# A change to a kernel

A Trainium2 kernel in Tile for eight cores. Each change is traced through the code before it is run; then its result is given, and at the end why.

## The inputs

From the reference program:

~~~python
kernel_name = 'mk_seq_postln_d1_jaxref_r8_83b021'
~~~

The reference program's inputs, by name, type and shape, before any split over the cores:

~~~text
L0_attn_embeddings: bfloat16 [8, 512, 128]
L0_attn_W_Q: bfloat16 [128, 128]
L0_attn_W_K: bfloat16 [128, 128]
L0_attn_W_V: bfloat16 [128, 128]
L0_ffn_gate_w: bfloat16 [128, 8]
L0_ffn_gate_b: bfloat16 [8]
L0_ffn_w1: bfloat16 [8, 128, 512]
L0_ffn_b1: bfloat16 [8, 512]
L0_ffn_w2: bfloat16 [8, 512, 128]
L0_ffn_b2: bfloat16 [8, 128]
L0_ffn_ln_g: bfloat16 [128]
L0_ffn_ln_b: bfloat16 [128]
~~~

## The kernel

This version passes the check below.

~~~python
import concourse.bass as bass
import concourse.tile as tile
from concourse import mybir
from concourse.libnrt import (
    PhysicalAddress,
    get_dma_mask_from_physical,
    logical_to_physical_core_id,
)
F32 = mybir.dt.float32
BF16 = mybir.dt.bfloat16
ALU = mybir.AluOpType
ACT = mybir.ActivationFunctionType
AX = mybir.AxisListType
ET = mybir.EngineType
NEG = -1.0e30
EPS = 1e-5
TEMP = 0.9
def input_shard_spec():
    return {"L0_attn_embeddings": (("core_a", "core_b", "hbm"), None, None)}
def _bcast(ap, parts):
    a = ap.unsqueeze(0)
    return a.broadcast_to([parts, *a.shape[1:]])
def kernel(tc, ins, outs):
    nc = tc.nc
    V, S, T, G = nc.vector, nc.scalar, nc.tensor, nc.gpsimd
    emb = ins["L0_attn_embeddings"]
    out = outs[0]
    scale = 1.0 / float(128.0) ** 0.5
    with (
        tc.sbuf_pool(name="const", bufs=1) as cp,
        tc.sbuf_pool(name="work", bufs=4) as wk,
        tc.sbuf_pool(name="hid", bufs=6) as hp,
        tc.psum_pool(name="ps", bufs=1) as ps,
    ):
        uid = [0]
        def bank(n):
            uid[0] += 1
            return ps.tile([128, 512], F32, name=f"b{uid[0]}", offset=2048 * n)
        def bankh(n):
            uid[0] += 1
            return ps.tile([128, 1024], BF16, name=f"b{uid[0]}", offset=2048 * n)
        def big(n):
            uid[0] += 1
            return ps.tile([128, 2, 512], F32, name=f"b{uid[0]}", offset=4096 * n)
        x_sb = cp.tile([128, 4, 128], BF16, name="x_sb")
        wq = cp.tile([128, 128], BF16, name="wq")
        wk_ = cp.tile([128, 128], BF16, name="wk")
        wva = cp.tile([128, 144], BF16, name="wva")
        gw = cp.tile([128, 8], BF16, name="gw")
        gb = cp.tile([128, 8], BF16, name="gb")
        w1 = cp.tile([128, 8, 512], BF16, name="w1")
        w1p = cp.tile([128, 8, 512], BF16, name="w1p")
        w2 = cp.tile([128, 8, 4, 128], BF16, name="w2")
        b2 = cp.tile([128, 2, 128], BF16, name="b2")
        lng = cp.tile([128, 128], BF16, name="lng")
        lnb = cp.tile([128, 128], BF16, name="lnb")
        w1d = ins["L0_ffn_w1"]
        w2d = ins["L0_ffn_w2"]
        def pairs(ap):
            return ap[256:512].rearrange("(i q t) d -> t q i d", i=2, t=2)
        def load_w1(es):
            nc.sync.dma_start(out=w1[:, es], in_=w1d[es].rearrange("e d f -> d e f"))
        def load_w2(es):
            nc.sync.dma_start(out=w2[:, es], in_=w2d[es].rearrange("e (p q) d -> p e q d", q=4))
        S.preload_act_table_set("natural_log_exp_and_others")
        V.memset(b2[:], 0.0)
        x_pr = cp.tile([128, 2, 2, 128], BF16, name="x_pr")
        nc.sync.dma_start(out=x_pr[:], in_=emb[0].rearrange("(a p c) d -> p a c d", a=2, c=2))
        nc.sync.dma_start(out=wq[:], in_=ins["L0_attn_W_Q"][:, :])
        nc.sync.dma_start(out=wk_[:], in_=ins["L0_attn_W_K"][:, :])
        nc.sync.dma_start(out=wva[:, 0:128], in_=ins["L0_attn_W_V"][:, :])
        nc.sync.dma_start(out=gw[:], in_=ins["L0_ffn_gate_w"][:, :])
        nc.sync.dma_start(out=x_sb[:, 0:2], in_=emb[0, 0:256].rearrange("(c p) d -> p c d", p=128))
        load_w1(slice(0, 1))
        row = cp.tile([128, 8, 512], BF16, name="row")
        def load_row(es):
            nc.sync.dma_start(out=row[:, es], in_=_bcast(w1d[es, 127, :], 128))
        load_row(slice(0, 2))
        load_w1(slice(1, 2))
        nc.sync.dma_start(out=gb[:], in_=_bcast(ins["L0_ffn_gate_b"][:], 128))
        nc.sync.dma_start(out=w1p[127:128].rearrange("o e f -> o (e f)"),
                          in_=ins["L0_ffn_b1"][:, :].rearrange("e f -> (e f)").unsqueeze(0))
        load_row(slice(2, 4))
        load_w1(slice(2, 4))
        for t in range(2):
            nc.sync.dma_start(out=x_sb[64 * t:64 * t + 64, 2:4], in_=pairs(emb[0])[t])
        load_w2(slice(0, 2))
        load_row(slice(4, 6))
        load_w1(slice(4, 6))
        load_w2(slice(2, 4))
        load_row(slice(6, 8))
        load_w1(slice(6, 8))
        load_w2(slice(4, 8))
        for k in range(2):
            nc.sync.dma_start(out=b2[8 * k:8 * k + 8, k], in_=ins["L0_ffn_b2"][:, :])
        nc.sync.dma_start(out=lnb[:], in_=_bcast(ins["L0_ffn_ln_b"][:], 128))
        nc.sync.dma_start(out=lng[:], in_=_bcast(ins["L0_ffn_ln_g"][:], 128))
        gath = [cp.tile([64, 7, 2, 128] if c > 1 else [128, 7, 128], BF16, name=f"gath{c}") for c in range(4)]
        groups = [list(range(8))]
        with (
            tc.collective(replica_groups=groups, shared_outs=[g[:] for g in gath], sems=4) as cc,
            tc.manual_schedule(engines={ET.PE, ET.Activation, ET.DVE, ET.Pool}),
        ):
            recv = cc.sems
            negones = cp.tile([128, 128], BF16, name="negones")
            V.memset(negones[:], -1.0)
            ident = cp.tile([128, 128], BF16, name="ident")
            V.memset(ident[:], 0.0)
            dummy = cp.tile([128, 1], F32, name="dummy")
            V.memset(dummy[:], 0.0)
            G.affine_select(out=ident[:], in_=ident[:], compare_op=ALU.not_equal, fill=1.0,
                            base=0, pattern=[[-1, 128]], channel_multiplier=1)
            wide = negones[:].unsqueeze(1).broadcast_to([128, 2, 128])
            wt = bank(7)
            def warm(k, wt=wt):
                for _ in range(k):
                    T.matmul(wt[:, 0:256].rearrange("p (a b) -> p a b", b=128), negones[:], wide)
            warm(8)
            maskq = cp.tile([128, 128], BF16, name="maskq")
            V.memset(maskq[:], 0.0)
            G.affine_select(out=maskq[:], in_=maskq[:], compare_op=ALU.is_ge, fill=NEG,
                            base=0, pattern=[[-1, 128]], channel_multiplier=1)
            maskp = cp.tile([128, 128], BF16, name="maskp")
            V.memset(maskp[:], 0.0)
            for t in range(2):
                G.affine_select(out=maskp[64 * t:64 * t + 64], in_=maskp[64 * t:64 * t + 64],
                                compare_op=ALU.is_ge, fill=NEG, base=t, pattern=[[-1, 128]], channel_multiplier=2)
            epst = cp.tile([128, 1], F32, name="epst")
            V.memset(epst[:], EPS)
            pbs = cp.tile([128, 2, 128], BF16, name="pbs")
            V.memset(pbs[:], 0.0)
            ones = cp.tile([128, 128], BF16, name="ones")
            V.memset(ones[:], 1.0)
            mhalf = cp.tile([128, 1], F32, name="mhalf")
            V.memset(mhalf[:], -0.5)
            va = cp.tile([128, 4, 137], BF16, name="va")
            V.memset(va[:, :, 136:137], 1.0)
            x1b = cp.tile([128, 4, 128], BF16, name="x1b")
            V.memset(x1b[:, :, 127:128], 1.0)
            tieb = cp.tile([128, 8], F32, name="tieb")
            for e in range(8):
                V.memset(tieb[:, e:e + 1], -1e-6 * e)
            xt = cp.tile([128, 512], BF16, name="xt")
            qt = cp.tile([128, 512], BF16, name="qt")
            kt = cp.tile([128, 512], BF16, name="kt")
            xt_ps = [bankh(0), bankh(1)]
            for a in range(2):
                for b in range(2):
                    T.transpose(xt_ps[a][:, b * 128:(b + 1) * 128], x_pr[:, a, b, :], ident[:])
            for i in range(2):
                S.copy(xt[:, i * 128:(i + 1) * 128].rearrange("d (p c) -> d p c", c=2),
                       xt_ps[0][:, 0:256].rearrange("d (c i p) -> d i p c", c=2, i=2)[:, i])
            V.tensor_copy(xt[:, 256:512].rearrange("d (p c) -> d p c", c=2),
                          xt_ps[1][:, 0:256].rearrange("d (c p) -> d p c", c=2))
            xtp = cp.tile([128, 256], BF16, name="xtp")
            V.tensor_copy(xtp[:].rearrange("d (i t q) -> d i t q", i=2, t=2),
                          xt_ps[1][:, 0:256].rearrange("d (t i q) -> d i t q", t=2, i=2))
            warm(1)
            for i in range(2):
                hs = slice(i * 128, (i + 1) * 128)
                q_ps, k_ps = bank(2 + 2 * i), bank(3 + 2 * i)
                T.matmul(q_ps[:, 0:128], wq[:], xt[:, hs])
                T.matmul(k_ps[:, 0:128], wk_[:], xt[:, hs])
                S.activation(qt[:, hs], q_ps[:, 0:128], ACT.Copy, scale=scale)
                V.tensor_copy(kt[:, hs], k_ps[:, 0:128])
            wvt_ps = bankh(6)
            T.transpose(wvt_ps[:, 0:128], wva[:, 0:128], ident[:])
            wvt = cp.tile([128, 128], BF16, name="wvt")
            S.copy(wvt[:], wvt_ps[:, 0:128])
            G.tensor_copy(wva[:, 136:144], gw[:])
            q2_ps = bank(0)
            T.matmul(q2_ps[:, 0:256], wq[:], xtp[:])
            S.activation(qt[:, 256:512], q2_ps[:, 0:256], ACT.Copy, scale=scale)
            csgb = cp.tile([128, 16], F32, name="csgb")
            def sm():
                sm_ps = bank(6)
                T.matmul(sm_ps[:, 0:8], wvt[:], gw[:])
                T.matmul(sm_ps[:, 8:16], ones[:], gw[:])
                S.copy(wva[:, 128:136], sm_ps[:, 0:8])
                S.copy(csgb[:, 0:8], sm_ps[:, 8:16])
            def k_hi():
                k2_ps = bank(1)
                T.matmul(k2_ps[:, 0:256], wk_[:], xt[:, 256:512])
                V.tensor_copy(kt[:, 256:512], k2_ps[:, 0:256])
            xe = cp.tile([128, 4, 136], F32, name="xe")
            G.tensor_copy(xe[:, 0:2, 0:128], x_sb[:, 0:2])
            sp = [None] * 4
            nm = [wk.tile([128, 1], F32, name="nm") for _ in range(4)]
            pq = [wk.tile([128, 512], BF16, name="pq") for _ in range(4)]
            pt = [wk.tile([128, 512], BF16, name="pt") for _ in range(4)]
            def s_mm(i, n):
                k = (i + 1) * 128
                sp[i] = bank(n)[:, 0:k]
                q = qt[:, i * 128:(i + 1) * 128]
                mask = (maskp if i > 1 else maskq)[:]
                if i == 0:
                    T.matmul(sp[i], ident[:], mask, start=True, stop=False)
                T.matmul(sp[i], q, kt[:, 0:k], start=(i > 0), stop=(i == 0))
                if i:
                    T.matmul(sp[i][:, k - 128:k], ident[:], mask, start=False, stop=True)
                if i == 3:
                    return lambda: V.tensor_reduce(nm[i][:], sp[i], AX.X, ALU.max, negate=True)
                V.tensor_reduce(nm[i][:], sp[i], AX.X, ALU.max, negate=True)
            def exps(i):
                S.activation(pq[i][:, 0:(i + 1) * 128], sp[i], ACT.Exp, bias=nm[i][:])
            def p_t(i, n):
                tp = bankh(n)
                for j in range(i + 1):
                    js = slice(j * 128, (j + 1) * 128)
                    T.transpose(tp[:, js], pq[i][:, js], ident[:])
                return lambda copy: copy(pt[i][:, 0:(i + 1) * 128], tp[:, 0:(i + 1) * 128])
            w1q = w1p[:].rearrange("d e (p q) -> d e q p", q=4)
            s_mm(0, 2)
            k_hi()
            sm()
            s_mm(1, 3)
            exps(0)
            def sub(e, eng=G):
                eng.tensor_tensor(w1p[0:127, e, :], w1[0:127, e, :], row[0:127, e, :], ALU.subtract)
            sub(0)
            def vproj(a):
                v_ps = bank(6 + a)
                for b in range(2):
                    c = 2 * a + b
                    T.matmul(v_ps[:, b * 144:b * 144 + 144], xt[:, c * 128:(c + 1) * 128], wva[:])
                if a:
                    for b in range(2):
                        T.matmul(v_ps[:, 288 + 8 * b:296 + 8 * b], xtp[:, b * 128:(b + 1) * 128], wva[:, 136:144])
                v3 = v_ps[:, 0:288].rearrange("p (b n) -> p b n", b=2)
                yield
                S.copy(va[:, 2 * a:2 * a + 2, 0:136], v3[:, :, 0:136])
                if a == 0:
                    S.copy(xe[:, 0:2, 128:136], v3[:, :, 136:144])
                else:
                    S.copy(xe[:, 2:4, 128:136], v_ps[:, 288:304].rearrange("p (b n) -> p b n", b=2))
                yield
            v0, v1 = vproj(0), vproj(1)
            next(v0), next(v0)
            exps(1)
            cp0 = p_t(0, 0)
            cp0(V.tensor_copy)
            s_mm(2, 4)
            s_tail = s_mm(3, 5)
            y = cp.tile([128, 4, 136], F32, name="y")
            mv = cp.tile([128, 4, 2], F32, name="mv")
            rstd = cp.tile([128, 4], F32, name="rstd")
            x1T = cp.tile([128, 4, 128], BF16, name="x1T")
            logit = cp.tile([128, 4, 8], F32, name="logit")
            m8 = cp.tile([128, 4, 8], F32, name="m8")
            p = cp.tile([128, 4, 8], F32, name="p")
            acc = cp.tile([128, 4, 128], F32, name="acc")
            xb = cp.tile([128, 4, 128], F32, name="xb")
            op = [None] * 4
            def pv(i, n):
                op[i] = bank(n)
                for j in range(i + 1):
                    T.matmul(op[i][:, 0:137], pt[i][:, j * 128:(j + 1) * 128], va[:, j, :],
                             start=(j == 0), stop=(j == i))
            def ln1(i):
                V.scalar_tensor_tensor(y[:, i, :], xe[:, i, :], op[i][:, 136:137], op[i][:, 0:136],
                                       ALU.mult, ALU.add)
                er2 = wk.tile([128, 1], F32, name="er2")
                V.tensor_scalar(er2[:], op[i][:, 136:137], EPS, op[i][:, 136:137], ALU.mult, ALU.mult)
                yield
                bs = wk.tile([128, 6], F32, name="bs")
                V.bn_stats(bs[:], y[:, i, 0:128])
                yield
                V.bn_aggr(mv[:, i, :], bs[:])
                yield
                ve = wk.tile([128, 1], F32, name="ve")
                if i == 0:
                    S.activation(ve[:], mv[:, i, 1:2], ACT.Ln, bias=er2[:])
                    S.activation(rstd[:, i:i + 1], ve[:], ACT.Exp, scale=-0.5)
                else:
                    V.tensor_scalar(ve[:], mv[:, i, 1:2], er2[:], None, ALU.add)
                    G.tensor_tensor(rstd[:, i:i + 1], ve[:], mhalf[:], ALU.pow)
                yield
                V.tensor_scalar(x1b[:, i, 0:127], y[:, i, 0:127], mv[:, i, 0:1], rstd[:, i:i + 1],
                                ALU.subtract, ALU.mult)
                yield
            x1tp = {}
            def x1t_copy(i, copy):
                copy(x1T[:, i, :], x1tp[i][:, 0:128])
            def x1t_mm(i, n, copy):
                x1tp[i] = tp = bankh(n)
                T.transpose(tp[:, 0:128], x1b[:, i, :], ident[:])
                if copy is not None:
                    x1t_copy(i, copy)
            def gate(a, n0, n1):
                t2 = slice(2 * a, 2 * a + 2)
                sh = [128, 2, 8]
                cs = csgb[:, 0:8].unsqueeze(1).broadcast_to(sh)
                gbb = csgb[:, 8:16].unsqueeze(1).broadcast_to(sh)
                lg = logit[:, t2, :]
                V.tensor_tensor(lg, cs, mv[:, t2, 0:1].broadcast_to(sh), ALU.mult)
                yield
                V.tensor_tensor(lg, y[:, t2, 128:136], lg, ALU.subtract)
                yield
                V.tensor_tensor(lg, lg, rstd[:, t2].unsqueeze(2).broadcast_to(sh), ALU.mult)
                yield
                V.tensor_tensor(lg, lg, gbb, ALU.add)
                yield
                for i in (2 * a, 2 * a + 1):
                    V.max(m8[:, i, :], logit[:, i, :])
                yield
                nb = wk.tile([128, 2], F32, name="nb")
                V.tensor_tensor(nb[:], m8[:, t2, 0], m8[:, t2, 1], ALU.add)
                kp = wk.tile(sh, F32, name="kp")
                V.tensor_tensor(kp[:], lg, m8[:, t2, 1:2].broadcast_to(sh), ALU.is_ge)
                yield
                z = wk.tile(sh, F32, name="z")
                V.scalar_tensor_tensor(z[:], lg, 2.0, nb[:].unsqueeze(2).broadcast_to(sh), ALU.mult, ALU.subtract)
                if a:
                    yield
                th = wk.tile(sh, F32, name="th")
                S.activation(th[:], z[:], ACT.Tanh, scale=0.5 / TEMP)
                yield
                V.tensor_scalar(th[:], th[:], 0.5, 0.5, ALU.mult, ALU.add)
                yield
                V.tensor_tensor(p[:, t2, :], kp[:], th[:], ALU.mult)
                pb = pbs[:, a, :]
                V.tensor_tensor(pb[:, 0:16].rearrange("p (a e) -> p a e", a=2), kp[:], th[:], ALU.mult)
                yield
                tp = bankh(n0)
                T.transpose(tp[:, 0:128], pb, ident[:])
                pT = wk.tile([128, 128], BF16, name="pT")
                (V.tensor_copy if a == 0 else S.copy)(pT[:], tp[:, 0:128])
                yield
                bp = bank(n1)
                T.matmul(bp[:, 0:256], pT[:], b2[:].rearrange("k a d -> k (a d)"))
                bpv = bp[:, 0:256].rearrange("p (a d) -> p a d", a=2)
                if a == 0:
                    V.tensor_tensor(acc[:, t2, :], bpv, acc[:, t2, :], ALU.add)
                else:
                    S.copy(acc[:, t2, :], bpv)
                yield
            def resid(i):
                G.tensor_scalar(xb[:, i, :], y[:, i, 0:128], mv[:, i, 0:1], rstd[:, i:i + 1], ALU.subtract, ALU.mult)
                G.tensor_tensor(xb[:, i, :], xb[:, i, :], lnb[:], ALU.add)
            w1q = w1p[:].rearrange("d e (p q) -> d e q p", q=4)
            hps, hsb = {}, {}
            def ffn1(i, a, n, bs=(0, 1)):
                for b in bs:
                    h_ps = bank(2 * n + b)
                    for f in range(4):
                        T.matmul(h_ps[:, f * 128:(f + 1) * 128], w1q[:, 2 * a + b, f, :], x1T[:, i, :])
                    h = hp.tile([128, 512], BF16, name="h")
                    S.activation(h[:], h_ps[:], ACT.Gelu)
                    hsb[i, a, b] = h
            yb = {}
            def ffn2(i, a, n, n2=None):
                y_ps = bank(n)
                yb[i, a] = ys = [y_ps[:, 0:128], y_ps[:, 128:256] if n2 is None else bank(n2)[:, 0:128]]
                for b in range(2):
                    e = 2 * a + b
                    h = hsb[i, a, b]
                    for f in range(4):
                        T.matmul(ys[b], h[:, f * 128:(f + 1) * 128], w2[:, e, f, :],
                                 start=(f == 0), stop=(f == 3))
            acc2 = cp.tile([128, 128], F32, name="acc2")
            zs = [cp.tile([128, 128], F32, name=f"z{k}") for k in range(2)]
            def combine(i, a, g=None):
                for b in range(2):
                    e = 2 * a + b
                    if i == 3 and a > 1 and b:
                        S.activation(zs[a - 2][:], yb[i, a][b], ACT.Copy, scale=p[:, i, e:e + 1])
                        G.tensor_tensor(acc2[:], acc2[:], zs[a - 2][:], ALU.add)
                        continue
                    dst = acc2[:] if i == 3 and b else acc[:, i, :]
                    if (e == 0 and i < 2) or (e == 1 and i == 3):
                        V.tensor_scalar(dst, yb[i, a][b], p[:, i, e:e + 1], None, ALU.mult)
                    else:
                        V.scalar_tensor_tensor(dst, yb[i, a][b], p[:, i, e:e + 1], dst, ALU.mult, ALU.add)
                    if b == 0 and g is not None:
                        go(g)
            def moments(src):
                bs = wk.tile([128, 6], F32, name="bs")
                V.bn_stats(bs[:], src)
                yield
                uid[0] += 1
                mv2 = cp.tile([128, 2], F32, name=f"mv2_{uid[0]}")
                V.bn_aggr(mv2[:], bs[:])
                yield
                return mv2
            def rsqrt(mv2):
                ve = wk.tile([128, 1], F32, name="ve")
                G.tensor_scalar(ve[:], mv2[:, 1:2], EPS, None, ALU.add)
                rs2 = wk.tile([128, 1], F32, name="rs2")
                G.tensor_tensor(rs2[:], ve[:], mhalf[:], ALU.pow)
                return rs2
            def finish(i):
                t = wk.tile([128, 128], F32, name="t")
                u = wk.tile([128, 128], F32, name="u")
                res = wk.tile([128, 128], BF16, name="res")
                if i < 3:
                    mv2 = yield from moments(acc[:, i, :])
                    rs2 = rsqrt(mv2)
                    V.scalar_tensor_tensor(u[:], acc[:, i, :], mv2[:, 0:1], lng[:], ALU.subtract, ALU.mult)
                    yield
                    V.scalar_tensor_tensor(t[:], u[:], rs2[:], xb[:, i, :], ALU.mult, ALU.add)
                    yield
                    mv3 = yield from moments(t[:])
                    rs3 = rsqrt(mv3)
                    yield
                    (V if i == 0 else G).tensor_scalar(res[:], t[:], mv3[:, 0:1], rs3[:], ALU.subtract, ALU.mult)
                else:
                    mv2 = yield from moments(acc[:, i, :])
                    sg = wk.tile([128, 1], F32, name="sg")
                    S.activation(sg[:], mv2[:, 1:2], ACT.Sqrt, bias=epst[:])
                    V.scalar_tensor_tensor(u[:], acc[:, i, :], mv2[:, 0:1], lng[:], ALU.subtract, ALU.mult)
                    e2 = wk.tile([128, 1], F32, name="e2")
                    V.tensor_scalar(e2[:], mv2[:, 1:2], EPS, EPS, ALU.add, ALU.mult)
                    V.scalar_tensor_tensor(t[:], xb[:, i, :], sg[:], u[:], ALU.mult, ALU.add)
                    mv3 = yield from moments(t[:])
                    sg3 = wk.tile([128, 1], F32, name="sg3")
                    S.activation(sg3[:], mv3[:, 1:2], ACT.Sqrt, bias=e2[:])
                    rs3 = wk.tile([128, 1], F32, name="rs3")
                    V.reciprocal(rs3[:], sg3[:])
                    V.tensor_scalar(res[:], t[:], mv3[:, 0:1], rs3[:], ALU.subtract, ALU.mult)
                if i == 1:
                    yield
                ts = slice(i * 128, (i + 1) * 128)
                for arm in tc.SwitchCoreId([ET.Pool, ET.SP], n=256):
                    rank = arm.logical % 8
                    base = arm.logical - rank
                    if rank:
                        dst = logical_to_physical_core_id(base, arm.node_id_4)
                        pa = PhysicalAddress.from_phys(dst, node_id=arm.node_id_4)
                        moves = [(gath[i][:, rank - 1], res[:])]
                        if i > 1:
                            moves = [(gath[i][:, rank - 1, t], res[64 * t:64 * t + 64]) for t in range(2)]
                        for dst_ap, src_ap in moves:
                            cc.remote_dma(
                                dst_ap, src_ap, remote_sem=recv[i], pid=pa.pnc, routing_id=pa.rid,
                                dma_engine_mask=get_dma_mask_from_physical(arm.pa.phys, dst),
                            )
                    else:
                        cc.wait_entry_barrier(synchronizes=[gath[i][:]])
                        if i > 1:
                            nc.sync.dma_start(out=pairs(out[0])[:, :, i - 2], in_=res[:])
                        else:
                            nc.sync.dma_start(out=out[0, ts], in_=res[:])
                        inc = sum(
                            get_dma_mask_from_physical(
                                logical_to_physical_core_id(base + k, arm.node_id_4), arm.pa.phys
                            ).bit_count()
                            for k in range(1, 8)
                        )
                        cc.wait_inc(recv[i], 2 * inc if i > 1 else inc, acquire=[gath[i][:]])
                        if i > 1:
                            nc.sync.dma_start(out=out[1:8, ts].rearrange("r (q t) d -> q r (t d)", t=2),
                                              in_=gath[i][:].rearrange("q r t d -> q r (t d)"))
                        else:
                            nc.sync.dma_start(out=out[1:8, ts].rearrange("r p d -> p r d"), in_=gath[i][:])
                yield
            def run(*gens):
                live = list(gens)
                while live:
                    for g in list(live):
                        if next(g, g) is g:
                            live.remove(g)
            def some(queue, k):
                while queue and k:
                    if next(queue[0], queue) is queue:
                        queue.pop(0)
                    else:
                        k -= 1
            L = [ln1(i) for i in range(4)]
            def go(g, k=1):
                for _ in range(k):
                    next(g, None)
            def once(*fns):
                for f in fns:
                    f()
                yield
            pv(0, 6)
            cp1 = p_t(1, 1)
            go(L[0])
            exps(2)
            cp1(S.copy)
            next(v1)
            go(L[0], 3)
            s_tail()
            go(L[0])
            pv(1, 3)
            cp2 = p_t(2, 4)
            exps(3)
            S.preload_act_table(ACT.Gelu)
            x1t_mm(0, 2, None)
            go(L[1])
            x1t_copy(0, V.tensor_copy)
            go(L[1], 3)
            G.tensor_tensor(csgb[:, 8:16], gb[:], tieb[:], ALU.add)
            G.tensor_copy(xe[:, 2:4, 0:128], x_sb[:, 2:4])
            sub(1, V)
            cp3 = p_t(3, 5)
            ffn1(0, 0, 0)
            next(v1)
            cp2(S.copy)
            pv(2, 6)
            cp3(S.copy)
            g0, g1 = gate(0, 4, 4), gate(1, 4, 4)
            go(L[1])
            x1t_mm(1, 3, None)
            go(g0, 2)
            pv(3, 7)
            go(g0)
            x1t_copy(1, V.tensor_copy)
            sub(2, V)
            ffn1(1, 0, 1)
            for e in range(3, 6):
                sub(e)
            go(g0)
            go(L[2])
            go(g0)
            go(L[3])
            go(g0, 2)
            ffn1(0, 1, 0)
            go(L[2])
            go(L[3])
            go(L[2])
            go(L[3])
            go(L[2])
            go(g0)
            go(L[3])
            ffn2(0, 0, 5)
            go(g1)
            go(g0)
            go(g1)
            combine(0, 0)
            ffn1(1, 1, 1)
            ffn2(1, 0, 6)
            go(L[2])
            combine(1, 0, g1)
            go(g1)
            sub(6)
            ffn1(0, 2, 0)
            ffn2(0, 1, 7)
            go(g0)
            sub(7, V)
            ffn1(1, 2, 1)
            ffn2(1, 1, 5)
            x1t_mm(2, 4, None)
            combine(0, 1, once(lambda: go(L[3]), lambda: x1t_copy(2, V.tensor_copy)))
            go(g1)
            combine(1, 1, g1)
            go(g1)
            ffn1(0, 3, 0)
            go(g1)
            ffn2(0, 2, 6)
            go(g0)
            combine(0, 2, g1)
            ffn1(1, 3, 1)
            ffn2(1, 2, 7)
            x1t_mm(3, 4, V.tensor_copy)
            combine(1, 2, g1)
            for i in range(4):
                resid(i)
            F = [finish(i) for i in range(4)]
            ffn1(2, 0, 0)
            ffn2(0, 3, 5)
            combine(0, 3)
            ffn1(2, 1, 1)
            go(g1)
            ffn2(1, 3, 6)
            go(F[0])
            combine(1, 3, F[0])
            ffn1(2, 2, 0)
            go(g1)
            ffn2(2, 0, 7)
            go(F[0])
            go(F[1])
            combine(2, 0, F[1])
            ffn1(2, 3, 1)
            ffn2(2, 1, 5)
            go(F[0])
            go(F[1])
            combine(2, 1, F[0])
            ffn1(3, 0, 0)
            ffn2(2, 2, 6)
            go(F[0])
            go(F[1])
            combine(2, 2, F[1])
            go(F[0])
            ffn1(3, 1, 1)
            ffn2(2, 3, 7)
            go(F[1], 2)
            combine(2, 3, F[0])
            go(F[1])
            ffn1(3, 2, 0)
            ffn2(3, 0, 5)
            go(F[2], 2)
            combine(3, 0, F[2])
            go(F[1])
            ffn1(3, 3, 1)
            ffn2(3, 1, 6)
            combine(3, 1)
            go(F[2])
            ffn2(3, 2, 7, 0)
            combine(3, 2)
            go(F[2])
            ffn2(3, 3, 1, 4)
            combine(3, 3)
            S.activation(dummy[:], dummy[:], ACT.Sqrt)
            go(F[2], 2)
            V.tensor_tensor(acc[:, 3, :], acc[:, 3, :], acc2[:], ALU.add)
            go(F[3])
            go(F[2], 9)
            go(F[3], 20)
~~~

## The check

Each version is built for the chip and then run in the instruction-level simulator with its race detector on. The run must end, and the outputs must be finite and agree with the reference within bounds. A version can fail by a data race, a semaphore race, a deadlock, NaN or inf, wrong values, a read of memory that it has not written, or a refusal by the build. The simulator fills memory that was never written with NaN and refuses most reads of bytes that still belong to an earlier tile. Tile gives a tile its slot at its first write; tiles of one tag take their slots in the order in which the code first writes them, while other ready work may be reordered; a deadlock over slots is found when the kernel is built. The race detector takes semaphore waits and drains, with what follows from them, as order. Queue order serves between TensorE's matmuls and transposes, except in the row-tile case below; on another engine it does not order a compute instruction's write after an earlier compute instruction's read, whatever the distance. It also counts as data races, when nothing orders them, two engines on one PSUM bank and 32-partition quadrant, reads included; two matmuls from different row tiles of one tiling mode into one bank and quadrant; and two Pool instructions in which different Q7 cores both read or both write the same 16 partitions, the cores being counted from each operand's start partition. A wait on an engine's compute instruction covers its earlier compute instructions. Most reads of SBUF or PSUM bytes last written under another tensor's name are refused, padding included.

## Change 1, to the kernel above

~~~diff
--- before.py
+++ after.py
@@ -218,6 +218,7 @@
             def sub(e, eng=G):
                 eng.tensor_tensor(w1p[0:127, e, :], w1[0:127, e, :], row[0:127, e, :], ALU.subtract)
             sub(0)
+            sub(1)
             def vproj(a):
                 v_ps = bank(6 + a)
                 for b in range(2):
@@ -476,46 +477,47 @@
             pv(0, 6)
             cp1 = p_t(1, 1)
             go(L[0])
+            cp1(S.copy)
             exps(2)
-            cp1(S.copy)
             next(v1)
             go(L[0], 3)
             s_tail()
             go(L[0])
             pv(1, 3)
-            cp2 = p_t(2, 4)
+            sub(2)
+            warm(3, bank(0))
             exps(3)
             S.preload_act_table(ACT.Gelu)
             x1t_mm(0, 2, None)
+            cp2 = p_t(2, 4)
             go(L[1])
             x1t_copy(0, V.tensor_copy)
             go(L[1], 3)
+            sub(3, V)
             G.tensor_tensor(csgb[:, 8:16], gb[:], tieb[:], ALU.add)
             G.tensor_copy(xe[:, 2:4, 0:128], x_sb[:, 2:4])
-            sub(1, V)
+            ffn1(0, 0, 0)
             cp3 = p_t(3, 5)
-            ffn1(0, 0, 0)
+            cp2(S.copy)
             next(v1)
-            cp2(S.copy)
+            ffn1(0, 1, 1)
             pv(2, 6)
             cp3(S.copy)
             g0, g1 = gate(0, 4, 4), gate(1, 4, 4)
             go(L[1])
-            x1t_mm(1, 3, None)
+            x1t_mm(1, 4, None)
             go(g0, 2)
             pv(3, 7)
             go(g0)
             x1t_copy(1, V.tensor_copy)
-            sub(2, V)
-            ffn1(1, 0, 1)
-            for e in range(3, 6):
+            ffn1(1, 0, 0)
+            for e in range(4, 6):
                 sub(e)
             go(g0)
             go(L[2])
             go(g0)
             go(L[3])
             go(g0, 2)
-            ffn1(0, 1, 0)
             go(L[2])
             go(L[3])
             go(L[2])
~~~

### Trace

1. The diff, in order.
   - Hunk 1 adds `sub(1)` on Pool, writing `w1p[0:127, 1]`.
   - Hunk 2 moves `cp1(S.copy)` ahead of `exps(2)` (bank 1, `pt[1]`).
   - `cp2 = p_t(2, 4)` moves below `x1t_mm(0, 2, None)` (bank 4).
   - `sub(2)` goes to Pool after `pv(1, 3)`, and `warm(3, bank(0))` is new.
   - `sub(3, V)` is new, and the old `sub(1, V)` and `sub(2, V)` are gone.
   - `ffn1(0, 0, 0)` moves ahead of `cp3`, and `cp2(S.copy)` ahead of `next(v1)`.
   - `ffn1(0, 1, 0)` becomes `ffn1(0, 1, 1)`, much earlier (banks 2 and 3, tag `h`).
   - `x1t_mm(1, 3, None)` becomes `x1t_mm(1, 4, None)` and uses bank 4. `ffn1(1, 0, 1)` becomes `ffn1(1, 0, 0)` (banks 0 and 1).
   - The Pool loop shrinks to `range(4, 6)`.

2. Coverage of the experts in `w1p`. Pool writes 0, 1, 2, then 4 and 5, then 6. VectorE writes 3 and, later, 7. Each index occurs once.
   Are they ready for their readers? `ffn1(0, 0, 0)` reads e = 0, 1 after `sub(0)` and `sub(1)`. `ffn1(0, 1, 1)` reads e = 2, 3 after `sub(2)` and `sub(3, V)`. `ffn1(0, 2, 0)` reads 4 and 5, still after the loop. Partition 127 comes from the `ins["L0_ffn_b1"]` DMA, which no `sub` touches. Every writer precedes its reader in the code, so Tile places a wait.

3. Can the early `sub(1)` and `sub(2)` stall Pool for ever? They need `w1[:, 1]`, `row[:, 0:2]`, `w1[:, 2:4]` and `row[:, 2:4]`, all loaded through `nc.sync` into bufs=1 tiles written by no engine beforehand. Those loads wait on nothing from Pool, so only time is lost.
   Both Pool operations start at partition 0 for inputs and output, so between these two each Q7 core keeps its own 16 partitions and no two cores meet. On VectorE, `sub(3, V)` has two SBUF inputs, both starting in quadrant 0.

4. `cp1(S.copy)` before `exps(2)`. The transposes `p_t(1, 1)` into bank 1 precede it, reading `pq[1]` from `exps(1)`. `exps(2)` reads bank 4 (`sp[2]`) and `nm[2]`, written much earlier. `pv(1, 3)` reads `pt[1]` after `cp1`. This swap closes.

5. `warm(3, bank(0))`. The default argument `wt=wt` is replaced by a new [128, 512] F32 tile in bank 0; `wt[:, 0:256]` is 1 KiB, inside one bank. `negones` and `wide` were written at the start. The last bank 0 tile was `p_t(0, 0)`, read by `cp0(V.tensor_copy)` earlier in the code, and the new tile must wait for its release. Nobody reads the warm result. The next tile there is `h_ps` for `ffn1(0, 0, 0)`, whose four matmuls use the same default start and stop as before and cover 512 columns. Does stale warm data add into it? `first_mm` clears the bank's bits, as the Trainium skill's PSUM page states, and each 128-column slice is one matmul. No accumulation results.

6. Banks by hand through the altered stretch:
   - bank 2: `sp[0]` is read by `exps(0)`; `x1t_mm(0, 2)` writes; `x1t_copy(0, V.tensor_copy)` reads; then `ffn1(0, 1, 1)` b = 0 writes.
   - bank 3: `pv(1, 3)` writes `op[1]`; the first `go(L[1])` reads it for `y` and `er2`, and no later step of `ln1` uses `op`; then `ffn1(0, 1, 1)` b = 1 writes.
   - bank 4: `sp[2]` is read by `exps(2)`; `p_t(2, 4)` writes; `cp2(S.copy)` reads; `x1t_mm(1, 4)` writes; `x1t_copy(1, V.tensor_copy)` reads. `gate(0, 4, 4)` first touches bank 4 at its tenth step, far later.
   - bank 5: `sp[3]` is read by `s_tail` and `exps(3)`; `p_t(3, 5)` writes; `cp3` reads; then `ffn2(0, 0, 5)`.
   - bank 1: `p_t(1)` is read by `cp1`, then `ffn1(0, 0, 0)` b = 1, its Gelu, then `ffn1(1, 0, 0)`.
   - bank 7: v1 is read by its second `next(v1)`, then `pv(3, 7)`.
   In every bank the last reader stands before the next writer, so no read falls on a replaced tile and no release lies ahead.

7. Was bank 3 the reason for the move to bank 4? With `ffn1(0, 1, 1)` in bank 3, `x1t_mm(1, 3)` would only have waited for a Gelu. Either placement is ordered; bank 4 is free after `cp2`.

8. Data for the moved stages. `pv(2, 6)` needs `pt[2]` from `cp2`, and `va[:, 2:4]` from the second `next(v1)`; both precede it. `pv(3, 7)` needs `pt[3]` from `cp3`, also earlier. `ffn1(0, 1, 1)` reads `x1T[:, 0]`, copied earlier. `exps(3)` stays before the Gelu preload, and the moved copies are plain Copy, which the Trainium skill's ScalarE page says is in every set.

9. The tag `h` has bufs=6. Before, `ffn1` ran (0,0), (1,0), (0,1), matching the order of `ffn2`. Now it runs (0,0), (0,1), (1,0): six live tiles.
   - `ffn2(0, 0, 5)` frees two; `ffn1(1, 1, 1)` takes them.
   - `ffn2(1, 0, 6)` frees the fifth and sixth, while (0,1) is still live.
   - `ffn1(0, 2, 0)` needs two slots before `ffn2(0, 1, 7)`, which follows it on TensorE.
   Does this deadlock? Under strict rotation the ninth tile would want the slot of (0,1) b = 0, whose reader lies behind the very matmuls feeding later Gelus. But Tile allocates from a free pool, and the two slots of (1,0) are free then: live are (0,1) and (1,1), four tiles, plus two makes six.

10. Onward: `ffn2(0, 1, 7)` frees two for `ffn1(1, 2, 1)`; `ffn2(1, 1, 5)` frees two for `ffn1(0, 3, 0)`; `ffn2(0, 2, 6)` for `ffn1(1, 3, 1)`. The live count never exceeds six, and the order is again that of the consumers.

11. Banks after the removed late `ffn1(0, 1, 0)`. `ffn1(1, 1, 1)` follows the Gelu of (0,1) in banks 2 and 3; `ffn1(0, 2, 0)` follows the Gelu of (1,0) in banks 0 and 1. `ffn2(1, 0, 6)` and `ffn2(0, 1, 7)` follow the first steps of `L[2]` and `L[3]`, which read `op[2]` and `op[3]`. All closed.

12. Weighing. No operand, index or bank breaks a rule, and the collective's semaphores are untouched. The riskiest place is the out-of-order release of `h` at `ffn1(0, 2, 0)`; it closes by free-pool allocation after `ffn2(1, 0, 6)`. If slots rotated instead, the build would find a deadlock. The forecast is a pass, with that as the remaining doubt.

Verdict before the run: it passes the check (chance of passing: 77 in 100).

### Result

The version passed the check.

## Why change 1 passed

A near version deadlocked:

~~~text
concourse.bass_interp.DeadlockException: Deadlock detected!
Tile b20_316 (needed by I-317, InstMatmult from kernel.py::226) is waiting for a slot of tag 'offset=14336 bytes=2048 bufs=1 align_bytes=32' of pool 'ps' (bufs=1); all of that tag's slots are held by b1_166.
If the tiles on a line above must be live at the same time, raise bufs= for their tag or give some of them another tag.
If tiles on the same bytes must be live at the same time, give one of them other bytes, for example with offset= or a larger ring window.
Core 0, ins I-318, InstMatmult from kernel.py::226 deadlocked waiting for instruction I-317, InstMatmult from kernel.py::226 to start in instruction I-318
[cut]
~~~

From that version to this one:

~~~diff
--- before.py
+++ after.py
@@ -486,5 +486,5 @@
             pv(1, 3)
             sub(2)
-            warm(3)
+            warm(3, bank(0))
             exps(3)
             S.preload_act_table(ACT.Gelu)
~~~

The easiest place to break is the added `warm(3, bank(0))`. PSUM tiles at one offset share one slot (`bufs=1` for `ps`), and Tile releases a tile only after all its accessors, including later ones.

The near version wrote `warm(3)`, whose default `wt=wt` is the tile from `wt = bank(7)`, the first bank made (b1). Between the opening warms and this call, the first `next(v1)` runs `vproj(1)`, whose `v_ps = bank(6 + a)` is a new bank 7 tile. Counting the `bank` and `bankh` calls makes it b20, at offset 2048 * 7 = 14336. The message says exactly this: `b20_316` needs the slot and `b1_166` holds it. b1 cannot be released before the later warm matmuls, which stand behind the blocked matmul in TensorE's order under `tc.manual_schedule`. The build finds the cycle.

`bank(0)` makes a fresh tile instead, so b1's last write is the earlier `warm(1)`. The previous bank 0 tile, from `p_t(0, 0)`, is last read by `cp0(V.tensor_copy)`, already issued. The next one is made by `ffn1(0, 0, 0)`, after the warm matmuls. The rule comes from the message and Tile's release per tile.

On a chip. No chip run of this version is shown, and a pass in the simulator leaves that open.

The trace in hindsight. The forecast was right. Step 5 decided it: it saw the default `wt=wt` replaced by a new bank 0 tile whose predecessor `cp0(V.tensor_copy)` had finished reading. It did not say what the old default would have done, namely hold bank 7 past `vproj(1)`. Step 12 instead named the `h` release at `ffn1(0, 2, 0)` as riskiest. One claim is false: steps 9 and 12 treat strict rotation of `h` as a deadlock, and step 12 says that the build would find one. A slot of `h` is first written by a Gelu on ScalarE, while the matmuls of `ffn1(0, 2, 0)` need only banks 0 and 1, which the Gelus of (1,0) have released. TensorE would still reach `ffn2(0, 1, 7)` and free the slot, so rotation would only have delayed that Gelu. The pass settles step 9's doubt: six slots of `h` suffice in the new order. Steps 6 and 11 on banks hold when recounted, including the tenth step of `gate(0, 4, 4)`.

To carry over. When a call is added that writes an existing single-slot PSUM tile again, check whether another tile on the same offset is first written between the old uses and the new one on the same engine; a fresh tile needs the same check against its own bank's neighbours.
